# A change to a kernel

A Trainium2 kernel in raw Bass. Each change is traced through the code before it is run; then its result is given, and at the end why.

## The inputs

From the reference program:

~~~python
kernel_name = 'mk_seq_postln_d1_jaxref_r8_047b36'
_drawn_inputs = setup_inputs
def setup_inputs(seed: int=0):
    np.random.seed(seed)
    _w = jnp.asarray
    def _L0_attn_setup():
        import jax, jax.numpy as jnp
        import numpy as np
        B, T, C = (4, 256, 128)
        NH = 16
        HS = C // NH
        key = jax.random.key(seed)
        k1, k2, k3, k4, k5 = jax.random.split(key, 5)
        s_in = 1.0 / np.sqrt(C)
        x = jax.random.normal(k1, (B, T, C), dtype=jnp.float32)
        w_attn = jax.random.normal(k2, (C, 3 * C), dtype=jnp.float32) * s_in
        b_attn = jnp.zeros((3 * C,), dtype=jnp.float32)
        w_proj = jax.random.normal(k3, (C, C), dtype=jnp.float32) * s_in
        b_proj = jnp.zeros((C,), dtype=jnp.float32)
        return {'x': x, 'w_attn': w_attn, 'b_attn': b_attn, 'w_proj': w_proj, 'b_proj': b_proj}
    _L0_attn_in = _L0_attn_setup()
    def _L0_ffn_setup():
        import jax, jax.numpy as jnp
        import numpy as np
        DIM = 128
        def _reference_tuple_inner(x, W_r, W_k, W_v, mu_r, mu_k):
            B, T, C = x.shape
            x_prev = jnp.concatenate([jnp.zeros((B, 1, C), x.dtype), x[:, :-1, :]], axis=1)
            xr = mu_r * x + (1.0 - mu_r) * x_prev
            xk = mu_k * x + (1.0 - mu_k) * x_prev
            r = jax.nn.sigmoid(jnp.einsum('btc,dc->btd', xr, W_r))
            k = jnp.einsum('btc,dc->btd', xk, W_k)
            k_act = jnp.square(jax.nn.relu(k))
            out = r * jnp.einsum('btc,dc->btd', k_act, W_v)
            new_state = x[:, -1, :]
            return (out, new_state)
        key = jax.random.key(seed)
        ks = jax.random.split(key, 6)
        B, T, C = (8, 256, DIM)
        x = jax.random.normal(ks[0], (B, T, C), dtype=jnp.float32)
        s = 1.0 / np.sqrt(C)
        W_r = jax.random.uniform(ks[1], (C, C), jnp.float32, -s, s)
        W_k = jax.random.uniform(ks[2], (C, C), jnp.float32, -s, s)
        W_v = jax.random.uniform(ks[3], (C, C), jnp.float32, -s, s)
        mu_r = jax.random.uniform(ks[4], (C,), jnp.float32)
        mu_k = jax.random.uniform(ks[5], (C,), jnp.float32)
        return {'x': x, 'W_r': W_r, 'W_k': W_k, 'W_v': W_v, 'mu_r': mu_r, 'mu_k': mu_k}
    _L0_ffn_in = _L0_ffn_setup()
    _d = {'L0_attn_x': _L0_attn_in['x'], 'L0_attn_w_attn': _L0_attn_in['w_attn'], 'L0_attn_b_attn': _L0_attn_in['b_attn'], 'L0_attn_w_proj': _L0_attn_in['w_proj'], 'L0_attn_b_proj': _L0_attn_in['b_proj'], 'L0_ffn_W_r': _L0_ffn_in['W_r'], 'L0_ffn_W_k': _L0_ffn_in['W_k'], 'L0_ffn_W_v': _L0_ffn_in['W_v'], 'L0_ffn_mu_r': _L0_ffn_in['mu_r'], 'L0_ffn_mu_k': _L0_ffn_in['mu_k']}
    _x0 = _d['L0_attn_x']
    _d['L0_attn_x'] = jax.random.normal(jax.random.fold_in(jax.random.key(seed), 1), (8, 512, 128), dtype=_x0.dtype)
    del _x0
    return _d
def setup_inputs(seed=0):
    import zlib
    import numpy as np
    out = dict(_drawn_inputs(seed))
    spreads = {'L0_attn_b_attn': (0.0, 0.1), 'L0_attn_b_proj': (0.0, 0.1)}
    factors = {'L0_ffn_W_r': 3.02, 'L0_ffn_mu_r': 6.064}
    for name, (base, spread) in spreads.items():
        noise = np.random.default_rng([zlib.crc32(name.encode()), seed]).standard_normal(out[name].shape)
        drawn = base * np.exp(spread * noise) if base else spread * noise
        out[name] = jnp.asarray(drawn.astype(out[name].dtype))
    for name, factor in factors.items():
        out[name] = (out[name] * factor).astype(out[name].dtype)
    return out
~~~

## The kernel

This version passes the check below. Parts that the changes do not touch are left out, as marked.

~~~python
from contextlib import ExitStack
import concourse.bass as bass
from concourse import mybir
F32 = mybir.dt.float32
BF16 = mybir.dt.bfloat16
U32 = mybir.dt.uint32
ALU = mybir.AluOpType
ACT = mybir.ActivationFunctionType
AX_X = mybir.AxisListType.X
P = 128
NB, T, C = 8, 512, 128
NH = 16
HD = C // NH
NT = T // P
HG = 4
SLOTS = NH // HG
SCALE = float(HD) ** -0.5
EPS = 1e-5
LOWEST = -3.4e38
MASKED = -1e30
Q_PARTS = (0, 0, 0, 1, 1, 2)
K_PARTS = (0, 1, 2, 0, 1, 0)
MAX_ROW = len(Q_PARTS) * HD
PAIRS = SLOTS // 2
VW = 32
PCOL = (0, 512, 1024, 896)
# ... lines 27 to 29 left out
EX_FILLS = [[(2 * p + h, t) for h, t in fill] for p in range(HG // 2) for fill in EX_PAIR]
MX_FILLS = [[(2 * p + h, t) for h, t in fill] for p in range(HG // 2) for fill in MX_PAIR]
EX_UNITS, MX_UNITS = len(EX_FILLS), len(MX_FILLS)
# ... lines 33 to 52 stand in the diff
        n[SHARED_BANK[name]] += 1
        at[-1, name] = n[SHARED_BANK[name]]
    for b in range(NB):
        for name in SHARED_ORDER:
            prev_missing = b == 0 and name in ("Y1", "ynT", "proj", "x1T", "kT", "r", "kv")
# ... lines 58 to 63 left out
        at[NB, name] = n[SHARED_BANK[name]]
    return at
SHARED_USES = shared_uses()
LOOP_FROM, LOOP_TO = 2, 6
# ... lines 68 to 70 left out
    first = SHARED_USES[LOOP_FROM, name]
    per = SHARED_USES[LOOP_FROM + 1, name] - first
    return (b - LOOP_FROM) * per + first
def wait(eng, sem, value):
    if not isinstance(value, int) or value > 0:
        eng.wait_ge(sem, value)
# ... lines 77 to 80 left out
def block_kernel(nc, x, w_attn, b_attn, w_proj, b_proj, W_r, W_k, W_v, mu_r, mu_k, out):
    with ExitStack() as ctx:
        def sb(name, shape, dt=F32):
            return ctx.enter_context(nc.sbuf_tensor(name, shape, dt))
        def sem(name):
            return ctx.enter_context(nc.semaphore(name))
        ident = sb("ident", [P, P])
# ... lines 88 to 91 left out
        zero_b = sb("zero_b", [2 * NH, T], BF16)
# ... lines 93 to 95 left out
        w_o = sb("w_o", [P, C])
        w_ffn = sb("w_ffn", [P, 3, C])
        w_ffnT = sb("w_ffnT", [P, 3, C])
# ... lines 99 to 104 left out
        mu = [sb(f"mu{i}", [P, 1]) for i in range(2)]
        mu_rest = [sb(f"mu_rest{i}", [P, 1]) for i in range(2)]
        exponent = sb("exponent", [P, NT])
        x_in = [sb(f"x_in{i}", [P, NT, C]) for i in range(2)]
        x_res = [sb(f"x_res{i}", [P, NT, C]) for i in range(2)]
        xT = sb("xT", [P, T])
        q_part = sb("q_part", [P, 3, T], BF16)
        k_part = sb("k_part", [P, 3, T], BF16)
        q_rest = sb("q_rest", [P, T])
        k_rest = sb("k_rest", [P, T])
        q_st = [sb(f"q_st{i}", [P, NH, T], BF16) for i in range(2)]
        k_st = [sb(f"k_st{i}", [P, NH, T], BF16) for i in range(2)]
        vals = [sb(f"vals{i}", [P, NT, NH, VW]) for i in range(2)]
        yn = sb("yn", [P, NT, C])
        ynT = sb("ynT", [P, T])
        h1 = sb("h1", [P, NT, C])
        x1 = sb("x1", [P, NT, C])
        mix_cur = [sb(f"mix_cur{i}", [P, T]) for i in range(2)]
        mix_prev = [sb(f"mix_prev{i}", [P, T]) for i in range(2)]
        mixT = [sb(f"mixT{i}", [P, T]) for i in range(2)]
        gate = sb("gate", [P, NT, C])
        relu = sb("relu", [P, T])
        kact = sb("kact", [P, T])
        gated = sb("gated", [P, NT, C])
        h2 = sb("h2", [P, NT, C])
        o_sb = sb("o_sb", [P, NT, C])
        stats = [sb(f"stats{i}", [P, NT, 6]) for i in range(2)]
        mv = [sb(f"mv{i}", [P, NT, 2]) for i in range(2)]
        var_eps = [sb(f"var_eps{i}", [P, NT]) for i in range(2)]
        rstd = [sb(f"rstd{i}", [P, NT]) for i in range(2)]
# ... lines 135 to 140 left out
        rden = sb("rden", [P, NT, HG, 2])
        def bank_of(name):
            return ctx.enter_context(nc.psum_tensor(name, [P, T], F32))
        mx_ps = [bank_of(f"mx_ps{i}") for i in range(MX_BANKS)]
        ex_ps = [bank_of(f"ex_ps{i}") for i in range(EX_BANKS)]
        pv_ps = bank_of("pv_ps")
# ... lines 147 to 153 left out
        consts_v = sem("consts_v")
        ones_stacked = [sem(f"ones_stacked{i}") for i in range(2)]
        q_stacked, k_stacked = sem("q_stacked"), sem("k_stacked")
# ... lines 157 to 161 left out
        pv_done, yT_done, rden_done = sem("pv_done"), sem("yT_done"), sem("rden_done")
# ... lines 163 to 165 left out
        mid = [sem("q_mid"), sem("k_mid")]
        low = [sem("q_low"), sem("k_low")]
        xres_ready = sem("xres_ready")
        bn = [sem("bn1"), sem("bn2")]
        mean_var = [sem("mean_var1"), sem("mean_var2")]
        var_ready = [sem("var_ready1"), sem("var_ready2")]
        rstd_ready = [sem("rstd_ready1"), sem("rstd_ready2")]
        x1_done, o_done, h2_done = sem("x1_done"), sem("o_done"), sem("h2_done")
# ... lines 174 to 179 stand in the diff
        Q_DMAS = 16 * (len(Q_PARTS) + 1)
        K_DMAS = 16 * len(K_PARTS)
        def fixed(b):
            return isinstance(b, int)
        def has_prev(b):
            return not fixed(b) or b >= 1
        def has_next(b):
            return not fixed(b) or b <= NB - 2
        def exists(b, g):
            return not fixed(b) or 0 <= SLOTS * b + g < NB * SLOTS
        def over_sequences(eng, body):
# ... lines 191 to 195 left out
            for b in range(LOOP_TO, NB):
                body(b, b % 2)
        def wait_full(eng, name, b):
            i = SHARED_BANK[name]
            wait(eng, sh_full[i], shared_use(name, b))
# ... lines 201 to 219 stand in the diff
                sp.dma_start(q_st[par][MAX_ROW:MAX_ROW + 2, first::SLOTS, :],
                             m_rows[:, :]).then_inc(rows_stacked, 16)
            def store(b):
                wait(sp, o_done, b * NT + NT)
                sp.dma_start(out_d[b], o_sb[:, :, :]).then_inc(stored, 16)
# ... lines 225 to 230 left out
            for w, wd in enumerate((W_r, W_k, W_v)):
                sp.dma_start(w_ffn[:, w, :], wd).then_inc(w_loaded, 16)
            sp.dma_start(w_o[:, :], w_proj).then_inc(w_loaded, 16)
            sp.dma_start(b_v[:, :], b_attn[2 * C:3 * C].rearrange("(p a) -> p a", a=1)).then_inc(vecs_loaded, 16)
            sp.dma_start(b_o[:, :], b_proj.partition_broadcast(P)).then_inc(vecs_loaded, 16)
            for i, m in enumerate((mu_r, mu_k)):
# ... lines 237 to 250 stand in the diff
                    if g == 0:
                        if not fixed(b) or b >= 2:
                            wait_read(sp, "proj", b - 1)
                        sp.dma_start(x_res[par][:, :, :], x_d[b]).then_inc(xres_loaded[par], 16)
                    if exists(b, g + 1):
# ... lines 256 to 263 left out
                    elif g == 1 and has_next(b):
                        for which in range(2):
                            stack(which, 2, b + 1, 1 - par)
                    if g == 2 and (not fixed(b) or b >= 2):
                        store(b - 2)
                    if g == 3 and (not fixed(b) or b + 2 < NB):
                        wait_read(sp, "xT", b - 1)
# ... lines 271 to 278 stand in the diff
            def bank(name, b):
                i = SHARED_BANK[name]
                wait(pe, sh_read[i], shared_use(name, b) - 1)
                return sh_ps[i], sh_full[i]
            def transpose4(name, b, src):
                ps, full = bank(name, b)
                for t in range(NT):
                    last = pe.transpose(ps[:, t * P:(t + 1) * P], src(t), ident[:, :])
                last.then_inc(full, 1)
            def product4(name, b, lhs, rhs):
                ps, full = bank(name, b)
                for t in range(NT):
                    last = mm(ps[:, t * P:(t + 1) * P], lhs[:, t * P:(t + 1) * P], rhs, start=True, stop=True)
# ... lines 292 to 354 left out
            def attention_transposed(step_b):
                wait_read(pe, "Y1", step_b)
                transpose4("ynT", step_b, lambda t: yn[:, t, :])
            def project(step_b):
                wait_read(pe, "ynT", step_b)
                product4("proj", step_b, ynT, w_o[:, :])
            def x1_transposed(step_b, b):
                wait(pe, x1_done, b * NT + NT)
                transpose4("x1T", step_b, lambda t: x1[:, t, :])
            def ffn_in(step_b, b):
                wait(pe, mixed, b * 2 + 1)
                product("kT", step_b, w_ffnT[:, 1, :], mixT[1][:, :])
            def ffn_gate(step_b, b):
                wait(pe, mixed, b * 2 + 2)
                product4("r", step_b, mixT[0], w_ffnT[:, 0, :])
            def ffn_out(step_b, b):
                wait(pe, kact_done, b + 1)
                product4("kv", step_b, kact, w_ffnT[:, 2, :])
# ... lines 373 to 378 left out
            pe.wait_ge(w_loaded, 64)
            ps, full = bank("wT", -1)
# ... lines 381 to 387 stand in the diff
            pe.wait_ge(ones_stacked[0], 16)
            for u in range(MX_UNITS):
# ... lines 390 to 395 left out
            def body(b, par):
                for g in range(SLOTS):
                    for step in range(STEPS):
# ... lines 399 to 405 left out
                        if step in PV_AT and exists(b, g - 1):
                            if g:
# ... lines 408 to 452 stand in the diff
                ps, read = wait_full(act, name, b)
                act.activation(dst, ps[0:dst.shape[0], 0:cols], ACT.Copy).then_inc(read, 1)
            def exps(b, g, u):
                if u == 0:
                    wait(act, pv_done, b * SLOTS + (g - 1))
                wait(act, ex_full, b * (SLOTS * EX_UNITS) + (g * EX_UNITS + u + 1))
                src = ex_ps[u % EX_BANKS][:, :]
                (h, t), *more = EX_FILLS[u]
                if (h + 1, t) in more:
                    src = src.rearrange("p (h q) -> p h q", h=2)
                    dst = probs[g % 2][:, h:h + 2, PCOL[t]:PCOL[t] + T - t * P]
# ... lines 464 to 469 left out
            def sums(b, j):
                wait(act, pv_done, b * SLOTS + (2 * j + 2))
                if j == 1:
                    wait_full(act, "Y0", b)
                elif has_prev(b):
                    wait_full(act, "Y1", b)
                act.activation(yT[:, :], pv_ps[:, :], ACT.Copy).then_inc(yT_done, 1)
            q_and_k = (("q", q_part, q_rest, b_q), ("k", k_part, k_rest, b_k))
            def highs(i, step_b, b):
                name, part, _, bias = q_and_k[i]
                wait(act, (q_stacked, k_stacked)[i], b * (Q_DMAS, K_DMAS)[i])
                ps, _ = wait_full(act, name, step_b)
                act.activation(part[:, 0, :], ps[:, :], ACT.Identity, bias=bias[:, 0:1]).then_inc(high[i], 1)
            def mids(i, step_b, b):
                name, part, rest, _ = q_and_k[i]
                wait_read(act, name, step_b)
                act.activation(part[:, 1, :], rest[:, :], ACT.Copy).then_inc(mid[i], 1)
# ... lines 487 to 503 left out
            def rectify(step_b):
                ps, read = wait_full(act, "kT", step_b)
                act.activation(relu[:, :], ps[:, :], ACT.Relu).then_inc(read, 1)
            def gates(step_b):
                ps, read = wait_full(act, "r", step_b)
                act.activation(gate[:, :, :], ps[:, :].rearrange("p (t c) -> p t c", t=NT), ACT.Tanh, scale=0.5
                               ).then_inc(read, 1)
# ... lines 511 to 514 left out
            mids(0, -1, 0)
            mids(1, -1, 0)
            act.wait_ge(consts_g, 12)
            values(-1, 0, 0)
# ... lines 519 to 562 stand in the diff
                filled = b * (SLOTS * MX_UNITS) + (g * MX_UNITS + u + 1)
                (h, t), *more = MX_FILLS[u]
# ... lines 565 to 572 left out
                src = mx_ps[u % MX_BANKS][:, 0:n * heads].rearrange("p (h k) -> p h k", h=heads)
# ... lines 574 to 582 left out
            def rests(i, step_b, b):
                name, part, rest, bias = (("q", q_part, q_rest, b_q), ("k", k_part, k_rest, b_k))[i]
                wait(dve, high[i], b + 1)
                wait(dve, low[i], b)
                ps, read = wait_full(dve, name, step_b)
                dve.scalar_tensor_tensor(out=rest[:, :], in0=ps[:, :], scalar=bias[:, 0:1], in1=part[:, 0, :],
                                         op0=ALU.add, op1=ALU.subtract).then_inc(read, 1)
            def normalise(name, step_b, b, j):
# ... lines 591 to 593 left out
                dve.reciprocal(r, y[:, :, 2 * HD:2 * HD + 2]).then_inc(rden_done, 1)
                wait(dve, rden_done, b * PAIRS + (j + 1))
                if j == 0 and has_prev(b):
                    wait_full(dve, "ynT", step_b)
# ... lines 598 to 613 stand in the diff
                wait(dve, xres_ready, b + 1)
                wait(dve, x1_done, b * NT)
# ... lines 616 to 648 stand in the diff
                dve.tensor_scalar(mu_rest[i][:, :], mu[i][:, :], -1.0, 1.0, ALU.mult, ALU.add).then_inc(consts_v, 1)
            dve.wait_ge(b_qk_loaded, 32)
            rests(0, -1, 0)
            rests(1, -1, 0)
            dve.memset(q_st[1][:, :, :].bitcast(U32), 0).then_inc(consts_v, 1)
# ... lines 654 to 660 left out
            def body(b, par):
                for g in range(SLOTS):
                    for step in range(STEPS):
                        if exists(b, g + 2):
                            if g < 2:
# ... lines 666 to 690 stand in the diff
                        else:
# ... lines 692 to 705 stand in the diff
                wait_apart(pool, exp_done, b * (SLOTS * EX_UNITS) + (g * EX_UNITS + 5 * pair + 5), passed_g)
                for t in range(NT):
# ... lines 708 to 717 stand in the diff
                                   b_out[:, :].unsqueeze(1).to_broadcast([P, NT, C]), ALU.add).then_inc(xres_ready, 1)
            def deviations(i, b):
                wait(pool, mean_var[i], b * NT + NT)
                wait_apart(pool, (x1_done, o_done)[i], b * NT, passed_g)
# ... lines 722 to 734 stand in the diff
                    pool.memset(dst[:, :, s, 2 * HD + s:2 * HD + s + 1], 1.0).then_inc(consts_g, 1)
            def squares(step_b):
                wait_read(pool, "kT", step_b)
                pool.tensor_tensor(kact[:, :], relu[:, :], relu[:, :], ALU.mult).then_inc(kact_done, 1)
# ... lines 739 to 755 left out
            pool.affine_select(out=mask_wide[:, T - P:T], in_=mask_wide[:, T - P:T], compare_op=ALU.is_ge,
                               fill=MASKED, base=0, pattern=[[-1, P]], channel_multiplier=1).then_inc(mask_ready, 1)
# ... lines 758 to 764 stand in the diff
            ones_column(1)
            pool.memset(exponent[:, :], -0.5).then_inc(consts_g, 1)
            for i in range(2):
# ... lines 768 to 795 stand in the diff
    import numpy as _np
# ... lines 797 to 810 left out
~~~

## The check

Each version is built for the chip and then run in the instruction-level simulator with its race detector on. The run must end, and the outputs must be finite and agree with the reference within bounds. A version can fail by a data race, a semaphore race, a deadlock, NaN or inf, wrong values, a read of memory that it has not written, or a refusal by the build. The simulator fills memory that was never written with NaN and refuses most reads of bytes that still belong to an earlier tile.

## Change 1, to the kernel above

~~~diff
--- before.py
+++ after.py
@@ -33,20 +33,25 @@
 STEPS = MX_UNITS
 EX_AT = {p * len(MX_PAIR) + i: p * len(EX_PAIR) + i for p in range(HG // 2) for i in range(len(EX_PAIR))}
 PV_AT = {2: 0, 4: 1, 6: 2, 8: 3}
+PE_AT = {"maxT0": 2, "maxT1": 15, "maxT2": 26, "maxT3": 39, "xT": 3, "q": 7, "k": 9, "v": 22, "Y0": 35,
+         "Y1": 12, "ynT": 16, "proj": 20, "x1T": 30, "kT": 38, "r": 41, "kv": 44}
+ACT_AT = {"maxT0": 3, "maxT1": 16, "maxT2": 27, "maxT3": 40, "xT": 5, "q": 8, "k": 12, "q_mid": 13, "k_mid": 15,
+          "v": 23, "sums0": 33, "sums1": 10, "ynT": 18, "share0": 31, "share1": 32, "share2": 34, "share3": 36,
+          "kT": 39, "r": 42}
+DVE_AT = {"Y0": 37, "Y1": 14, "q": 10, "k": 13, "add1": 21, "stats1": 22, "stats1b": 23, "aggregates1": 24,
+          "norm1": 27, "norm1b": 28, "gated": 45, "add2": 45, "stats2": 46, "stats2b": 47, "aggregates2": 0,
+          "norm2": 3, "norm2b": 4}
+POOL_AT = {"deviations2": 0, "residual": 0, "q_low": 3, "k_low": 3, "deviations1": 6, "mix1": 7, "mix0": 9,
+           "squares": 9}
 MX_BANKS = 3
 EX_BANKS = 2
 def head_of(g, h):
     return h * SLOTS + g
-SHARED_ORDER = (
-    "maxT0 xT q k Y1 "
-    "ynT maxT1 proj "
-    "x1T maxT2 v Y0 kT "
-    "r maxT3 kv"
-).split()
+SHARED_ORDER = sorted(PE_AT, key=PE_AT.get)
 HEAD_ORDER = "xT q k v wT bp maxT3".split()
-TAIL_ORDER = "Y1 ynT proj x1T kT r kv".split()
-SHARED_BANK = dict.fromkeys("maxT0 q Y1 maxT1 x1T Y0 r kv wT".split(), 0) | \
-    dict.fromkeys("xT k ynT proj maxT2 v kT maxT3 bp".split(), 1)
+TAIL_ORDER = ["Y1"]
+SHARED_BANK = dict.fromkeys("maxT0 q Y1 maxT1 proj maxT2 Y0 maxT3 kv wT".split(), 0) | \
+    dict.fromkeys("xT k ynT v x1T kT r bp".split(), 1)
 def shared_uses():
     n, at = [0, 0], {}
     for name in HEAD_ORDER:
@@ -174,6 +179,11 @@
         key_shares, mixed = sem("key_shares"), sem("mixed")
         kact_done = sem("kact_done")
         stored = sem("stored")
+        yn_half, ynT_half, proj_half = sem("yn_half"), sem("ynT_half"), sem("proj_half")
+        ynT_copied, h1_half, x1T_half = sem("ynT_copied"), sem("h1_half"), sem("x1T_half")
+        prev_half, mixed_half, kT_half = sem("prev_half"), sem("mixed_half"), sem("kT_half")
+        kact_half, r_half, gate_half = sem("kact_half"), sem("r_half"), sem("gate_half")
+        kv_half, gated_half, h2_half = sem("kv_half"), sem("gated_half"), sem("h2_half")
         passed_v, passed_g, passed_s = sem("passed_v"), sem("passed_g"), sem("passed_s")
         x_d = x.rearrange("b (t p) c -> b p t c", p=P)
         out_d = out.rearrange("b (t p) c -> b p t c", p=P)
@@ -201,19 +211,25 @@
             return sh_ps[i], sh_read[i]
         def wait_read(eng, name, b):
             wait(eng, sh_read[SHARED_BANK[name]], shared_use(name, b))
+        ynT_ps, proj_ps, x1T_ps = mx_ps
+        kT_ps, kv_ps = ex_ps
+        r_ps = pv_ps
+        HALF = T // 2
+        half_tiles = lambda half: range(half * NT // 2, (half + 1) * NT // 2)
+        half_cols = lambda half: slice(half * HALF, (half + 1) * HALF)
         block = ctx.enter_context(nc.Block())
         @block.sync
         def _(sp):
             def stack(which, part, b, par):
                 if part == 0:
                     wait_apart(sp, exp_done, (b - 1) * (SLOTS * EX_UNITS), passed_s)
+                if which == 0 and part == 0:
+                    sp.dma_start(q_st[par][MAX_ROW:MAX_ROW + 2, :, :], zero_b[:, :]).then_inc(q_stacked, 16)
                 st, part_of, sem_of = ((q_st[par], q_part, q_stacked), (k_st[par], k_part, k_stacked))[which]
                 wait(sp, (high, mid, low)[part][which], b + 1)
                 for band, band_part in enumerate((Q_PARTS, K_PARTS)[which]):
                     if band_part == part:
                         sp.dma_start(st[band * HD:(band + 1) * HD, :, :], part_of[:, part, :]).then_inc(sem_of, 16)
-                if which == 0 and part == 0:
-                    sp.dma_start(st[MAX_ROW:MAX_ROW + 2, :, :], zero_b[:, :]).then_inc(q_stacked, 16)
             def stack_maxima(b, par, g, step_b, name):
                 wait_read(sp, name, step_b)
                 first = head_of(g, 0)
@@ -237,14 +253,14 @@
                 sp.dma_start(mu[i][:, :], m.rearrange("(p a) -> p a", a=1)).then_inc(vecs_loaded, 16)
             sp.wait_ge(consts_g, 5)
             sp.dma_start(k_st[0][MAX_ROW:MAX_ROW + 2, :, :], neg_one[:, :]).then_inc(ones_stacked[0], 16)
-            sp.wait_ge(consts_v, 1)
+            sp.wait_ge(consts_v, 4)
             for part in range(3):
                 for which in range(2):
                     stack(which, part, 0, 0)
             sp.dma_start(x_in[1][:, :, :], x_d[1]).then_inc(xin_loaded[1], 16)
             sp.wait_ge(consts_g, 13)
             sp.dma_start(k_st[1][MAX_ROW:MAX_ROW + 2, :, :], neg_one[:, :]).then_inc(ones_stacked[1], 16)
-            sp.wait_ge(consts_v, 7)
+            sp.wait_ge(consts_v, 8)
             stack_maxima(0, 0, 0, -1, "maxT3")
             def body(b, par):
                 for g in range(SLOTS):
@@ -271,8 +287,12 @@
                         sp.dma_start(x_in[par][:, :, :], x_d[b + 2]).then_inc(xin_loaded[par], 16)
             over_sequences(sp, body)
             store(NB - 2)
-            store(NB - 1)
-            sp.wait_ge(stored, 16 * NB)
+            for half in range(2):
+                tiles = half_tiles(half)
+                sp.wait_ge(o_done, (NB - 1) * NT + tiles.stop)
+                sp.dma_start(out_d[NB - 1][:, tiles.start:tiles.stop, :], o_sb[:, tiles.start:tiles.stop, :]
+                             ).then_inc(stored, 16)
+            sp.wait_ge(stored, 16 * (NB + 1))
         @block.tensor
         def _(pe):
             mm = pe.matmul
@@ -381,7 +401,7 @@
             for w in range(3):
                 last = pe.transpose(ps[:, w * P:(w + 1) * P], w_ffn[:, w, :], ident[:, :])
             last.then_inc(full, 1)
-            pe.wait_ge(consts_v, 4)
+            pe.wait_ge(consts_v, 5)
             ps, full = bank("bp", -1)
             mm(ps[:, 0:C], b_v_wide[:, :], w_o[:, :], start=True, stop=True).then_inc(full, 1)
             pe.wait_ge(consts_g, 9)
@@ -408,45 +428,69 @@
                                 weighted_values(b, par, g - 1, PV_AT[step])
                             else:
                                 weighted_values(b - 1, 1 - par, SLOTS - 1, PV_AT[step])
-                        if step == 3 and exists(b, g + 1):
+                        at = g * STEPS + step
+                        if at == PE_AT[f"maxT{g}"] and exists(b, g + 1):
                             max_transposed(f"maxT{g}", b, b, g + 1)
-                        if (g, step) == (2, 10):
+                        if at == PE_AT["Y0"]:
                             back_to_rows("Y0", b, b, 0)
                         if has_next(b):
-                            if (g, step) == (0, 4):
+                            if at == PE_AT["xT"]:
                                 x_transposed(b, b + 1, 1 - par)
-                            elif (g, step) == (0, 6):
+                            if at == PE_AT["q"]:
                                 queries(b)
-                            elif (g, step) == (0, 8):
+                            if at == PE_AT["k"]:
                                 keys(b)
-                            elif (g, step) == (2, 7):
+                            if at == PE_AT["v"]:
                                 values(b)
                         if has_prev(b):
-                            if (g, step) == (0, 10):
+                            if at == PE_AT["Y1"]:
                                 back_to_rows("Y1", b, b - 1, 1)
-                            elif (g, step) == (1, 1):
+                            if at == PE_AT["ynT"]:
                                 attention_transposed(b)
-                            elif (g, step) == (1, 4):
+                            if at == PE_AT["proj"]:
                                 project(b)
-                            elif (g, step) == (2, 2):
+                            if at == PE_AT["x1T"]:
                                 x1_transposed(b, b - 1)
-                            elif (g, step) == (2, 11):
+                            if at == PE_AT["kT"]:
                                 ffn_in(b, b - 1)
-                            elif (g, step) == (3, 1):
+                            if at == PE_AT["r"]:
                                 ffn_gate(b, b - 1)
-                            elif (g, step) == (3, 5):
+                            if at == PE_AT["kv"]:
                                 ffn_out(b, b - 1)
             over_sequences(pe, body)
             last_b = NB - 1
             for t in range(NT):
                 weighted_values(last_b, last_b % 2, SLOTS - 1, t)
             back_to_rows("Y1", NB, last_b, 1)
-            attention_transposed(NB)
-            project(NB)
-            x1_transposed(NB, last_b)
-            ffn_in(NB, last_b)
-            ffn_gate(NB, last_b)
-            ffn_out(NB, last_b)
+            for half in range(2):
+                pe.wait_ge(yn_half, half + 1)
+                for t in half_tiles(half):
+                    last = pe.transpose(ynT_ps[:, t * P:(t + 1) * P], yn[:, t, :], ident[:, :])
+                last.then_inc(ynT_half, 1)
+            for half in range(2):
+                pe.wait_ge(ynT_copied, half + 1)
+                for t in half_tiles(half):
+                    last = mm(proj_ps[:, t * P:(t + 1) * P], ynT[:, t * P:(t + 1) * P], w_o[:, :], start=True, stop=True)
+                last.then_inc(proj_half, 1)
+            for half in range(2):
+                pe.wait_ge(x1_done, last_b * NT + half_tiles(half).stop)
+                for t in half_tiles(half):
+                    last = pe.transpose(x1T_ps[:, t * P:(t + 1) * P], x1[:, t, :], ident[:, :])
+                last.then_inc(x1T_half, 1)
+            for half in range(2):
+                cols = half_cols(half)
+                pe.wait_ge(mixed_half, 2 * half + 1)
+                mm(kT_ps[:, cols], w_ffnT[:, 1, :], mixT[1][:, cols], start=True, stop=True).then_inc(kT_half, 1)
+                pe.wait_ge(mixed_half, 2 * half + 2)
+                for t in half_tiles(half):
+                    last = mm(r_ps[:, t * P:(t + 1) * P], mixT[0][:, t * P:(t + 1) * P], w_ffnT[:, 0, :],
+                              start=True, stop=True)
+                last.then_inc(r_half, 1)
+                pe.wait_ge(kact_half, half + 1)
+                for t in half_tiles(half):
+                    last = mm(kv_ps[:, t * P:(t + 1) * P], kact[:, t * P:(t + 1) * P], w_ffnT[:, 2, :],
+                              start=True, stop=True)
+                last.then_inc(kv_half, 1)
         @block.scalar
         def _(act):
             def copy(name, b, dst, cols=T):
@@ -519,44 +563,58 @@
             copy("wT", -1, w_ffnT[:, :, :].rearrange("p w c -> p (w c)"), 3 * C)
             max_rows("maxT3", -1, 0)
             act.wait_ge(consts_g, 16)
-            act.wait_ge(consts_v, 6)
+            act.wait_ge(consts_v, 7)
             def body(b, par):
                 for g in range(SLOTS):
                     for step in range(STEPS):
                         if step in EX_AT:
                             exps(b, g, EX_AT[step])
-                        if step == 4 and exists(b, g + 1):
+                        at = g * STEPS + step
+                        if at == ACT_AT[f"maxT{g}"] and exists(b, g + 1):
                             max_rows(f"maxT{g}", b, b * SLOTS + (g + 1))
-                        if (g, step) == (2, 9):
+                        if at == ACT_AT["sums0"]:
                             sums(b, 0)
+                        if at == ACT_AT["sums1"] and has_prev(b):
+                            sums(b - 1, 1)
                         if has_next(b):
-                            if (g, step) == (0, 5):
+                            if at == ACT_AT["xT"]:
                                 copy("xT", b, xT[:, :])
-                            elif (g, step) in ((0, 7), (0, 9)):
-                                highs((step - 7) // 2, b, b + 1)
-                            elif (g, step) in ((0, 10), (1, 1)):
-                                mids(g, b, b + 1)
-                            elif (g, step) == (2, 8):
+                            for i, name in enumerate(("q", "k")):
+                                if at == ACT_AT[name]:
+                                    highs(i, b, b + 1)
+                                if at == ACT_AT[f"{name}_mid"]:
+                                    mids(i, b, b + 1)
+                            if at == ACT_AT["v"]:
                                 values(b, b + 1, 1 - par)
                         if has_prev(b):
-                            if (g, step) == (0, 9):
-                                sums(b - 1, 1)
-                            elif (g, step) == (1, 2):
+                            if at == ACT_AT["ynT"]:
                                 copy("ynT", b, ynT[:, :])
-                            elif g == 2 and step in (3, 5, 6, 7):
-                                share((3, 5, 6, 7).index(step), b, b - 1)
-                            elif (g, step) == (3, 0):
+                            for i in range(4):
+                                if at == ACT_AT[f"share{i}"]:
+                                    share(i, b, b - 1)
+                            if at == ACT_AT["kT"]:
                                 rectify(b)
-                            elif (g, step) == (3, 2):
+                            if at == ACT_AT["r"]:
                                 gates(b)
             over_sequences(act, body)
             last_b = NB - 1
             sums(last_b, 1)
-            copy("ynT", NB, ynT[:, :])
-            for i in range(4):
-                share(i, NB, last_b)
-            rectify(NB)
-            gates(NB)
+            for half in range(2):
+                cols = half_cols(half)
+                act.wait_ge(ynT_half, half + 1)
+                act.activation(ynT[:, cols], ynT_ps[:, cols], ACT.Copy).then_inc(ynT_copied, 1)
+            for half in range(2):
+                first = max(half * HALF, 1)
+                act.wait_ge(x1T_half, half + 1)
+                for i in (1, 0):
+                    act.activation(mix_prev[i][:, first:(half + 1) * HALF], x1T_ps[:, first - 1:(half + 1) * HALF - 1],
+                                   ACT.Copy, scale=mu_rest[i][:, 0:1]).then_inc(prev_half, 1)
+            for half in range(2):
+                tiles = half_tiles(half)
+                act.wait_ge(r_half, half + 1)
+                act.activation(gate[:, tiles.start:tiles.stop, :],
+                               r_ps[:, half_cols(half)].rearrange("p (t c) -> p t c", c=C), ACT.Tanh, scale=0.5
+                               ).then_inc(gate_half, 1)
         @block.vector
         def _(dve):
             def reduce_maxima(b, g, u):
@@ -598,16 +656,17 @@
                 dst = yn[:, :, :].rearrange("p t (h g d) -> p (t h) g d", h=HG, d=HD)[:, :, 2 * j:2 * j + 2, :]
                 dve.tensor_tensor(dst, y[:, :, 0:2 * HD].rearrange("p i (s d) -> p i s d", s=2),
                                   r.unsqueeze(3).to_broadcast([P, NT * HG, 2, HD]), ALU.mult).then_inc(read, 1)
-            def statistics(i, b, src):
+            def statistics(i, b, src, tiles):
+                for t in tiles:
+                    dve.bn_stats(stats[i][:, t, :], src[:, t, :]).then_inc(bn[i], 1)
+            def aggregates(i, b):
                 wait(dve, rstd_ready[i], b)
-                for t in range(NT):
-                    dve.bn_stats(stats[i][:, t, :], src[:, t, :]).then_inc(bn[i], 1)
                 wait_apart(dve, bn[i], b * NT + NT, passed_v)
                 for t in range(NT):
                     dve.bn_aggr(mv[i][:, t, :], stats[i][:, t, :]).then_inc(mean_var[i], 1)
-            def normed(i, b, src, dst, done):
+            def normed(i, b, src, dst, done, tiles):
                 wait(dve, rstd_ready[i], b + 1)
-                for t in range(NT):
+                for t in tiles:
                     dve.tensor_scalar(dst[:, t, :], src[:, t, :], mv[i][:, t, 0:1], rstd[i][:, t:t + 1],
                                       ALU.subtract, ALU.mult).then_inc(done, 1)
             def attention_added(step_b, b, par):
@@ -616,33 +675,39 @@
                 ps, read = wait_full(dve, "proj", step_b)
                 dve.tensor_tensor(h1[:, :, :], ps[:, :].rearrange("p (t c) -> p t c", t=NT), x_res[par][:, :, :],
                                   ALU.add).then_inc(read, 1)
-            def attention_statistics(step_b, b):
+            def attention_statistics(step_b, b, tiles=range(NT)):
                 wait_read(dve, "proj", step_b)
-                statistics(0, b, h1)
-            def attention_normed(step_b, b):
+                statistics(0, b, h1, tiles)
+            def attention_aggregates(b):
+                aggregates(0, b)
+            def attention_normed(step_b, b, tiles=range(NT)):
                 wait(dve, h2_done, b)
-                normed(0, b, h1, x1, x1_done)
-            def ffn_added(step_b, b):
+                normed(0, b, h1, x1, x1_done, tiles)
+            def ffn_gated(step_b, b):
                 wait(dve, o_done, b * NT)
                 ps, read = wait_full(dve, "kv", step_b)
                 wait_read(dve, "r", step_b)
                 dve.scalar_tensor_tensor(out=gated[:, :, :], in0=gate[:, :, :], scalar=1.0,
                                          in1=ps[:, :].rearrange("p (t c) -> p t c", t=NT),
                                          op0=ALU.add, op1=ALU.mult).then_inc(read, 1)
+            def ffn_added(step_b, b):
                 wait_read(dve, "kv", step_b)
                 dve.scalar_tensor_tensor(out=h2[:, :, :], in0=gated[:, :, :], scalar=0.5, in1=x1[:, :, :],
                                          op0=ALU.mult, op1=ALU.add).then_inc(h2_done, 1)
-            def ffn_statistics(b):
+            def ffn_statistics(b, tiles=range(NT)):
                 wait(dve, h2_done, b + 1)
-                statistics(1, b, h2)
-            def ffn_normed(b):
+                statistics(1, b, h2, tiles)
+            def ffn_aggregates(b):
+                aggregates(1, b)
+            def ffn_normed(b, tiles=range(NT)):
                 wait(dve, stored, b * 16)
-                normed(1, b, h2, o_sb, o_done)
-            dve.memset(q_st[0][:, :, :].bitcast(U32), 0).then_inc(consts_v, 1)
+                normed(1, b, h2, o_sb, o_done, tiles)
+            dve.memset(q_st[0][:, 0:NH // 2, :].bitcast(U32), 0).then_inc(consts_v, 1)
             dve.wait_ge(w_in_loaded, 16)
             for i, w in enumerate((w_q, w_k)):
                 dve.tensor_copy(w[:, :].rearrange("p (d h) -> p d h", d=HD),
                                 w_in[:, i * C:(i + 1) * C].rearrange("p (h d) -> p d h", d=HD)).then_inc(consts_v, 1)
+            dve.memset(q_st[0][:, NH // 2:NH, :].bitcast(U32), 0).then_inc(consts_v, 1)
             dve.wait_ge(vecs_loaded, 64)
             dve.tensor_copy(b_v_wide[:, :], b_v[:, 0:1].to_broadcast([P, P])).then_inc(consts_v, 1)
             for i in range(2):
@@ -666,25 +731,43 @@
                                 reduce_maxima(b, g + 2, step)
                             else:
                                 reduce_maxima(b + 1, g - 2, step)
-                        if (g, step) == (2, 11):
+                        at = g * STEPS + step
+                        if at == DVE_AT["Y0"]:
                             normalise("Y0", b, b, 0)
-                        if has_next(b) and (g, step) in ((0, 8), (0, 10)):
-                            rests((step - 8) // 2, b, b + 1)
-                        if (g, step) == (0, 3) and (not fixed(b) or b >= 2):
-                            ffn_normed(b - 2)
+                        if has_next(b):
+                            for i, name in enumerate(("q", "k")):
+                                if at == DVE_AT[name]:
+                                    rests(i, b, b + 1)
+                        if not fixed(b) or b >= 2:
+                            if at == DVE_AT["aggregates2"]:
+                                ffn_aggregates(b - 2)
+                            if at == DVE_AT["norm2"]:
+                                ffn_normed(b - 2, (0, 1))
+                            if at == DVE_AT["norm2b"]:
+                                ffn_normed(b - 2, (2, 3))
                         if has_prev(b):
-                            if (g, step) == (0, 11):
+                            if at == DVE_AT["Y1"]:
                                 normalise("Y1", b, b - 1, 1)
-                            elif (g, step) == (1, 5):
+                            if at == DVE_AT["add1"]:
                                 attention_added(b, b - 1, 1 - par)
-                            elif (g, step) == (1, 6):
-                                attention_statistics(b, b - 1)
-                            elif (g, step) == (2, 0):
-                                attention_normed(b, b - 1)
-                            elif (g, step) == (3, 6):
+                            if at == DVE_AT["stats1"]:
+                                attention_statistics(b, b - 1, (0, 1))
+                            if at == DVE_AT["stats1b"]:
+                                attention_statistics(b, b - 1, (2, 3))
+                            if at == DVE_AT["aggregates1"]:
+                                attention_aggregates(b - 1)
+                            if at == DVE_AT["norm1"]:
+                                attention_normed(b, b - 1, (0, 1))
+                            if at == DVE_AT["norm1b"]:
+                                attention_normed(b, b - 1, (2, 3))
+                            if at == DVE_AT["gated"]:
+                                ffn_gated(b, b - 1)
+                            if at == DVE_AT["add2"]:
                                 ffn_added(b, b - 1)
-                            elif (g, step) == (3, 8):
-                                ffn_statistics(b - 1)
+                            if at == DVE_AT["stats2"]:
+                                ffn_statistics(b - 1, (0, 1))
+                            if at == DVE_AT["stats2b"]:
+                                ffn_statistics(b - 1, (2, 3))
                     if exists(b, g + 2):
                         if g < 2:
                             max_parts(b, g + 2, f"maxT{g}", b)
@@ -692,14 +775,69 @@
                             max_parts(b + 1, g - 2, f"maxT{g}", b)
             over_sequences(dve, body)
             last_b = NB - 1
+            ffn_aggregates(last_b - 1)
             ffn_normed(last_b - 1)
-            normalise("Y1", NB, last_b, 1)
-            attention_added(NB, last_b, last_b % 2)
-            attention_statistics(NB, last_b)
-            attention_normed(NB, last_b)
-            ffn_added(NB, last_b)
-            ffn_statistics(last_b)
-            ffn_normed(last_b)
+            y_ps, _ = wait_full(dve, "Y1", NB)
+            y = y_ps[:, :].rearrange("p (t h w) -> p (t h) w", t=NT, h=HG)
+            rec = rden[:, :, :, :].rearrange("p t h s -> p (t h) s")
+            dve.reciprocal(rec, y[:, :, 2 * HD:2 * HD + 2]).then_inc(rden_done, 1)
+            dve.wait_ge(rden_done, NB * PAIRS)
+            for half in range(2):
+                part = slice(half * NT * HG // 2, (half + 1) * NT * HG // 2)
+                dst = yn[:, :, :].rearrange("p t (h g d) -> p (t h) g d", h=HG, d=HD)[:, part, SLOTS - 2:SLOTS, :]
+                dve.tensor_tensor(dst, y[:, part, 0:2 * HD].rearrange("p i (s d) -> p i s d", s=2),
+                                  rec[:, part, :].unsqueeze(3).to_broadcast([P, NT * HG // 2, 2, HD]), ALU.mult
+                                  ).then_inc(yn_half, 1)
+            def sum_statistics(i, half, total, total_done):
+                tiles = half_tiles(half)
+                dve.wait_ge(total_done, half + 1)
+                for t in tiles:
+                    dve.bn_stats(stats[i][:, t, :], total[:, t, :]).then_inc(bn[i], 1)
+                dve.wait_ge(bn[i], last_b * NT + tiles.stop)
+                for t in tiles:
+                    dve.bn_aggr(mv[i][:, t, :], stats[i][:, t, :]).then_inc(mean_var[i], 1)
+            def half_normed(i, half, total, dst, done):
+                dve.wait_ge(rstd_ready[i], last_b + half + 1)
+                for t in half_tiles(half):
+                    dve.tensor_scalar(dst[:, t, :], total[:, t, :], mv[i][:, t, 0:1], rstd[i][:, t:t + 1],
+                                      ALU.subtract, ALU.mult).then_inc(done, 1)
+            dve.wait_ge(xres_ready, NB)
+            for half in range(2):
+                tiles = half_tiles(half)
+                dve.wait_ge(proj_half, half + 1)
+                dve.tensor_tensor(h1[:, tiles.start:tiles.stop, :],
+                                  proj_ps[:, half_cols(half)].rearrange("p (t c) -> p t c", c=C),
+                                  x_res[last_b % 2][:, tiles.start:tiles.stop, :], ALU.add).then_inc(h1_half, 1)
+                sum_statistics(0, half, h1, h1_half)
+            for half in range(2):
+                half_normed(0, half, h1, x1, x1_done)
+            for half in range(2):
+                for n, i in enumerate((1, 0)):
+                    dve.wait_ge(prev_half, 2 * half + n + 1)
+                    cols = half_cols(half)
+                    dve.scalar_tensor_tensor(out=mixT[i][:, cols], in0=x1T_ps[:, cols], scalar=mu[i][:, 0:1],
+                                             in1=mix_prev[i][:, cols], op0=ALU.mult, op1=ALU.add
+                                             ).then_inc(mixed_half, 1)
+            for half in range(2):
+                cols = half_cols(half)
+                dve.wait_ge(kT_half, half + 1)
+                dve.scalar_tensor_tensor(out=kact[:, cols], in0=kT_ps[:, cols], scalar=0.0, in1=kT_ps[:, cols],
+                                         op0=ALU.max, op1=ALU.mult).then_inc(kact_half, 1)
+            for half in range(2):
+                tiles = half_tiles(half)
+                here = slice(tiles.start, tiles.stop)
+                dve.wait_ge(kv_half, half + 1)
+                dve.wait_ge(gate_half, half + 1)
+                dve.scalar_tensor_tensor(out=gated[:, here, :], in0=gate[:, here, :], scalar=1.0,
+                                         in1=kv_ps[:, half_cols(half)].rearrange("p (t c) -> p t c", c=C),
+                                         op0=ALU.add, op1=ALU.mult).then_inc(gated_half, 1)
+                dve.wait_ge(gated_half, half + 1)
+                dve.scalar_tensor_tensor(out=h2[:, here, :], in0=gated[:, here, :], scalar=0.5, in1=x1[:, here, :],
+                                         op0=ALU.mult, op1=ALU.add).then_inc(h2_half, 1)
+                sum_statistics(1, half, h2, h2_half)
+            dve.wait_ge(stored, 16 * last_b)
+            for half in range(2):
+                half_normed(1, half, h2, o_sb, o_done)
         @block.gpsimd
         def _(pool):
             def zero_behind(b, g, pair):
@@ -708,10 +846,10 @@
                     blocks = probs[g % 2][:, 2 * pair:2 * pair + 2, PCOL[t]:PCOL[t] + P]
                     pool.affine_select(out=blocks, in_=blocks, compare_op=ALU.is_ge, fill=0.0, base=0,
                                        pattern=[[0, 2], [1, P]], channel_multiplier=-1).then_inc(causal, 1)
-            def lows(b):
-                for i, (part, rest) in enumerate(((q_part, q_rest), (k_part, k_rest))):
-                    wait(pool, mid[i], b + 1)
-                    pool.tensor_tensor(part[:, 2, :], rest[:, :], part[:, 1, :], ALU.subtract).then_inc(low[i], 1)
+            def lows(i, b):
+                part, rest = ((q_part, q_rest), (k_part, k_rest))[i]
+                wait(pool, mid[i], b + 1)
+                pool.tensor_tensor(part[:, 2, :], rest[:, :], part[:, 1, :], ALU.subtract).then_inc(low[i], 1)
             def residual_biased(b, par):
                 wait(pool, xres_loaded[par], (b // 2 + 1) * 16 if fixed(b) else (b - par) * 8 + 16)
                 pool.tensor_tensor(x_res[par][:, :, :], x_res[par][:, :, :],
@@ -722,13 +860,14 @@
                 pool.tensor_scalar(var_eps[i][:, :], mv[i][:, :, 1], EPS, None, ALU.add).then_inc(var_ready[i], 1)
                 wait(pool, var_ready[i], b + 1)
                 pool.tensor_tensor(rstd[i][:, :], var_eps[i][:, :], exponent[:, :], ALU.pow).then_inc(rstd_ready[i], 1)
-            def mix(step_b, b):
+            def mix(i, step_b, b):
+                if i == 1:
+                    wait(pool, key_shares, b + 1)
+                else:
+                    wait_read(pool, "x1T", step_b)
                 if has_prev(b):
-                    wait_full(pool, "r", step_b - 1)
-                wait(pool, key_shares, b + 1)
-                pool.tensor_tensor(mixT[1][:, :], mix_cur[1][:, :], mix_prev[1][:, :], ALU.add).then_inc(mixed, 1)
-                wait_read(pool, "x1T", step_b)
-                pool.tensor_tensor(mixT[0][:, :], mix_cur[0][:, :], mix_prev[0][:, :], ALU.add).then_inc(mixed, 1)
+                    wait_full(pool, ("r", "kT")[i], step_b - 1)
+                pool.tensor_tensor(mixT[i][:, :], mix_cur[i][:, :], mix_prev[i][:, :], ALU.add).then_inc(mixed, 1)
             def ones_column(par):
                 dst = vals[par][:, :, :, :].rearrange("p t (i s) w -> p (t i) s w", s=2)
                 for s in range(2):
@@ -758,7 +897,8 @@
             pool.memset(vals[0][:, :, :, :], 0.0).then_inc(consts_g, 1)
             pool.wait_ge(consts_g, 10)
             ones_column(0)
-            lows(0)
+            lows(0, 0)
+            lows(1, 0)
             pool.memset(k_st[1][:, :, :].bitcast(U32), 0).then_inc(consts_g, 1)
             pool.memset(vals[1][:, :, :, :], 0.0).then_inc(consts_g, 1)
             pool.wait_ge(consts_g, 14)
@@ -768,28 +908,45 @@
                 pool.memset(mix_prev[i][:, 0:1], 0.0).then_inc(consts_g, 1)
             pool.wait_ge(consts_g, 19)
             wait_read(pool, "bp", -1)
+            def others(b, par, at):
+                if at == POOL_AT["deviations2"] and (not fixed(b) or b >= 2):
+                    deviations(1, b - 2)
+                if at == POOL_AT["residual"]:
+                    residual_biased(b, par)
+                if has_next(b):
+                    if at == POOL_AT["q_low"]:
+                        lows(0, b + 1)
+                    if at == POOL_AT["k_low"]:
+                        lows(1, b + 1)
+                if has_prev(b):
+                    if at == POOL_AT["deviations1"]:
+                        deviations(0, b - 1)
+                    if at == POOL_AT["mix1"]:
+                        mix(1, b, b - 1)
+                    if at == POOL_AT["mix0"]:
+                        mix(0, b, b - 1)
+                    if at == POOL_AT["squares"]:
+                        squares(b)
             def body(b, par):
                 for g in range(SLOTS):
-                    if g == 0:
-                        residual_biased(b, par)
-                    elif g == 1 and has_next(b):
-                        lows(b + 1)
-                    elif (g, has_prev(b)) == (3, True):
-                        squares(b)
+                    others(b, par, 3 * g)
                     zero_behind(b, g, 0)
-                    if (g, has_prev(b)) == (1, True):
-                        deviations(0, b - 1)
-                    elif (g, has_prev(b)) == (2, True):
-                        mix(b, b - 1)
-                    elif (g, has_prev(b)) == (3, True):
-                        deviations(1, b - 1)
+                    others(b, par, 3 * g + 1)
                     zero_behind(b, g, 1)
+                    others(b, par, 3 * g + 2)
             over_sequences(pool, body)
             last_b = NB - 1
-            deviations(0, last_b)
-            mix(NB, last_b)
-            squares(NB)
-            deviations(1, last_b)
+            deviations(1, last_b - 1)
+            for i in range(2):
+                for half in range(2):
+                    tiles = half_tiles(half)
+                    here = slice(tiles.start, tiles.stop)
+                    pool.wait_ge(mean_var[i], last_b * NT + tiles.stop)
+                    pool.tensor_scalar(var_eps[i][:, here], mv[i][:, here, 1], EPS, None, ALU.add
+                                       ).then_inc(var_ready[i], 1)
+                    pool.wait_ge(var_ready[i], last_b + half + 1)
+                    pool.tensor_tensor(rstd[i][:, here], var_eps[i][:, here], exponent[:, here], ALU.pow
+                                       ).then_inc(rstd_ready[i], 1)
 _INS = ["L0_attn_x", "L0_attn_w_attn", "L0_attn_b_attn", "L0_attn_w_proj", "L0_attn_b_proj",
         "L0_ffn_W_r", "L0_ffn_W_k", "L0_ffn_W_v", "L0_ffn_mu_r", "L0_ffn_mu_k"]
 def kernel(**inputs):
~~~

### Trace

1. The hunks in order.
 - Tables: `PE_AT`, `ACT_AT`, `DVE_AT` and `POOL_AT` are new. `SHARED_ORDER` is sorted from `PE_AT`, `TAIL_ORDER` is `["Y1"]`, and `SHARED_BANK` moves proj, maxT2 and maxT3 to bank 0 and x1T and r to bank 1.
 - Fifteen `*_half`/`ynT_copied` semaphores are added. The mx, ex and pv banks get tail names.
 - SP: the `zero_b` DMA comes first in `stack`; the `consts_v` waits become 4 and 8; the last store is split in two.
 - PE: steps come from the table, a `consts_v` wait becomes 5, and the tail is in halves.
 - ACT: steps come from the table, a `consts_v` wait becomes 7, and the tail is in halves.
 - DVE: statistics and aggregates are split, gating and adding are split, the q_st[0] memset is split, and the tail is in halves.
 - Pool: `lows(i, b)`, `mix(i, ...)`, `others`, and a tail in halves.

2. Shared order. Sorted by `PE_AT`: maxT0 2, xT 3, q 7, k 9, Y1 12, maxT1 15, ynT 16, proj 20, v 22, maxT2 26, x1T 30, Y0 35, kT 38, maxT3 39, r 41, kv 44. Bank 0 has nine uses per sequence and bank 1 seven. No two PE steps are equal, and the max steps 2, 15, 26 and 39 lie in g = 0, 1, 2 and 3, with twelve steps to a group. The numbering matches the PE issue order.

3. Does any bank wait close a cycle? Bank 0 readers: maxT0 ACT 3, q DVE 10, Y1 DVE 14, maxT1 ACT 16, proj DVE 21, maxT2 ACT 27, Y0 DVE 37, maxT3 ACT 40, kv DVE 45. Each comes before the next bank 0 write. Bank 1 readers: xT ACT 5, k DVE 13, ynT ACT 18, v ACT 23, x1T ACT 36, kT ACT 39, r ACT 42; these also precede the next write. Pool squares at 9 (start of g=3) waits for ACT 39. PE 38 needs the g=2 causal work and mix1, which Pool has already done. No cycle appears in the printed lines.

4. `mix`: `wait_full(pool, ("r", "kT")[i], step_b - 1)` gives kT for i=1, the reader of mixT[1], and r for i=0, the reader of mixT[0]. Pool reaches mix1 at 7 and mix0 at 9, so `mixed` reaches 2b+1 and then 2b+2, as `ffn_in` and `ffn_gate` expect.

5. `statistics` no longer waits for `rstd_ready`. Could bn_stats overwrite stats that bn_aggr still reads? The previous sequence's `normed` waited `rstd_ready[i] >= b+1`, which Pool raises after `mean_var` is complete. For i=0 that is DVE 27, before the next 22; for i=1 it is DVE 3, before 46. Closed. `aggregates2` at 0 for b-2 follows stats2 at 46 and 47 of the prior step, and deviations2 at Pool 0 feeds norm2 at 3.

6. `consts_v` increments: first memset 1, w_q 2, w_k 3, second memset 4, b_v_wide 5, mu_rest 6 and 7, q_st[1] 8. The waits 4, 5, 7 and 8 agree.

7. Early zero DMA: can its +16 stand in for a missing part of the sequence before? For b'=1 the exp wait has value 0, but SP first passes `stack_maxima(0, 0, 0, -1, "maxT3")`, which waits for a read of maxima made from sequence 0's full stack. Later, the exp wait for all of b'-2 follows the PE scores of b'-1, which need all 48 rows. The PE wait itself is left out. On what is printed, this closes.

8. Last store: two DMAs give 16*9 = 144, the SP value. DVE's `stored >= 112` comes before both are issued, since they need `o_done` 30 and 32.

9. Tail bank ownership. `ynT_ps` is mx_ps[0], whose last DVE read precedes `yn_half`. ex_ps and pv_ps were last read by ACT before the copies that lead to `mixed_half`. Handing the banks over is sound.

10. Tail, inside one bank. `bank_of` makes [128, 512] F32, which is 2048 bytes per partition, exactly one bank. PE runs `pe.wait_ge(yn_half, half + 1)`, transposes into ynT_ps columns 0:256 and raises `ynT_half` to 1. On its second trip it waits only for `yn_half` 2, a DVE increment, and writes columns 256:512. ACT meanwhile waits `ynT_half, half + 1` = 1 and reads `ynT_ps[:, cols]`, columns 0:256. Does PE wait for `ynT_copied` before that second trip? Its first such wait stands in the following loop, before proj. So nothing orders ACT's read of half 0 against PE's write of half 1. The bytes differ, but the bank and all four quadrants are the same. The Trainium skill's PSUM page says two engines on one bank and quadrant at once collide even at disjoint columns, and asks for a guard per bank.

11. The same pattern recurs.
 - proj_ps: DVE adds half 0 after `proj_half` 1, while PE waits only for `ynT_copied` 2 before writing half 1.
 - x1T_ps: both x1T halves depend on `x1_done`, so PE may write half 1 while ACT reads half 0. DVE's half 0 read, after `prev_half` 2, is unordered with ACT's half 1 read.
 - kT_ps: half 1 is written after PE waited `kact_half` 1, so it is ordered with DVE's half 0 read.
 - r_ps: nothing on PE waits for `gate_half`, so ACT's Tanh of half 0 is unordered with the half 1 product.
 - kv_ps: DVE's half 0 read is likewise unordered with the half 1 product.

12. Operands of the new kact line: `in0=kT_ps[:, cols], scalar=0.0, in1=kT_ps[:, cols]`. Both tensor inputs are in PSUM. The PSUM page allows a VectorE instruction one tensor input from PSUM; with two, the chip reads the second as zeros and reports no error. kact would then be 0 for sequence 7, giving wrong values. A builder that enforces the rule would refuse it earlier; nothing printed shows such a check, and the page describes a silent run.

13. Other tail numbers. `rstd_ready[i]` is awaited at last_b+1 and last_b+2, and Pool gives 8 and 9. `prev_half` 1 to 4 comes in order i=1, 0, 1, 0 on both sides. `first - 1` handles the one-token shift, with column 0 already zeroed. `x1_done` 30 and 32 match the NT counts.

14. Weighing. The steady part holds. The tail shares banks between engines without ordering, first at ynT_ps (step 10), on ordinary timing as soon as the second half of yn is ready. The double PSUM input (step 12) comes later in the run, but would come first if the build checks it. The forecast is a data race by PSUM bank conflict, with a build refusal as the main alternative.

Verdict before the run: it fails with a data race (chance of passing: 17 in 100).

### Result

The version was refused by the build.

~~~text
AssertionError: scalar_tensor_tensor: in0 and in1 cannot both be in PSUM; an instruction reads at most one non-scalar input from PSUM (copy one to SBUF first)
  line 965, in kernel: block_kernel(nc, *args)
  line 618, in block_kernel: @block.vector
  line 824, in _: dve.scalar_tensor_tensor(out=kact[:, cols], in0=kT_ps[:, cols], scalar=0.0, in1=kT_ps[:, cols],
~~~

## Trying a fix

Step 12 found this fault: the message's line 824 is its new kact line, where `in0` and `in1` are both `kT_ps[:, cols]`, against the one PSUM input allowed. The builder enforces the rule. No other printed line has two PSUM inputs.

~~~diff
--- before.py
+++ after.py
@@ -184,4 +184,5 @@
         prev_half, mixed_half, kT_half = sem("prev_half"), sem("mixed_half"), sem("kT_half")
         kact_half, r_half, gate_half = sem("kact_half"), sem("r_half"), sem("gate_half")
+        relu_half = sem("relu_half")
         kv_half, gated_half, h2_half = sem("kv_half"), sem("gated_half"), sem("h2_half")
         passed_v, passed_g, passed_s = sem("passed_v"), sem("passed_g"), sem("passed_s")
@@ -822,6 +823,7 @@
                 cols = half_cols(half)
                 dve.wait_ge(kT_half, half + 1)
-                dve.scalar_tensor_tensor(out=kact[:, cols], in0=kT_ps[:, cols], scalar=0.0, in1=kT_ps[:, cols],
-                                         op0=ALU.max, op1=ALU.mult).then_inc(kact_half, 1)
+                dve.tensor_scalar(relu[:, cols], kT_ps[:, cols], 0.0, None, ALU.max).then_inc(relu_half, 1)
+                dve.wait_ge(relu_half, half + 1)
+                dve.tensor_tensor(kact[:, cols], relu[:, cols], relu[:, cols], ALU.mult).then_inc(kact_half, 1)
             for half in range(2):
                 tiles = half_tiles(half)
~~~

`tensor_scalar` now reads PSUM once, and the square reads only `relu` in SBUF after `relu_half` 1 or 2. Pool's last read of `relu` precedes `kact_done`, PE's kv product and `kT_half`, so reuse is ordered. PE's second kT product still follows `kact_half` 1. One semaphore is added. The risk that remains is the bank sharing of steps 10 and 11, which the refusal hid; it keeps the odds near even. Chance of passing: 52 in 100.

The patched version failed with a data race.

~~~text
PsumBankConflict: PSUM bank conflict (core 0): Activation READ(mx_ps0) and the earlier PE WRITE(mx_ps0) both use PSUM bank 0, partitions 0-31, and nothing orders them: the earlier instruction is PE instruction #2219 and engine Activation is only synchronized with PE instructions through #2217. Two engines may not access one 2048-byte PSUM bank within the same 32-partition quadrant at the same time, reads included and whether or not their bytes overlap (here partitions 0-127 on PE and 0-127 on Activation): the bank is one single-ported RAM per partition and the hardware does not arbitrate. On trn2 the NEFF runs to completion and NRT reports TRAINIUM_NC_ERROR_TYPE_PSUM_COLLISION (NRT_EXEC_COMPLETED_WITH_ERR, code 1004), a colliding read can return corrupted data and a colliding Activation or DVE write is mostly dropped; measured for every pairing of a PE write, an Activation read or write and a DVE read or write in one block, clean across quadrants and across banks. Order the two with a semaphore wait, or put them on different banks. (neuron-cc's scheduler fences such pairs, in a pass 
~~~

### A second try, on top of the first

The first fault is gone: the run reaches the tail and shows the bank sharing of step 10. The message, cut at its end, names Activation's read of `mx_ps0` and the earlier PE write #2219; Activation is synchronized only through #2217. PE writes `ynT_ps` half 1 after `yn_half` 2, without waiting for the copy of half 0. Step 11's places share the slip: `proj_ps`, `x1T_ps`, `r_ps` and `kv_ps`. PE must therefore wait for half 0's reader: `ynT_copied`, `h1_half`, `mixed_half` 2, `gate_half` and `gated_half`. Within one `x1T_ps` half, DVE's i=1 read after `prev_half` 1 also meets Activation's i=0 read, so DVE must wait for both increments. Waits keep the halves; all eight banks are already in use, likely, counting the left-out shared pair.

~~~diff
--- before.py
+++ after.py
@@ -466,4 +466,5 @@
             for half in range(2):
                 pe.wait_ge(yn_half, half + 1)
+                wait(pe, ynT_copied, half)
                 for t in half_tiles(half):
                     last = pe.transpose(ynT_ps[:, t * P:(t + 1) * P], yn[:, t, :], ident[:, :])
@@ -471,4 +472,5 @@
             for half in range(2):
                 pe.wait_ge(ynT_copied, half + 1)
+                wait(pe, h1_half, half)
                 for t in half_tiles(half):
                     last = mm(proj_ps[:, t * P:(t + 1) * P], ynT[:, t * P:(t + 1) * P], w_o[:, :], start=True, stop=True)
@@ -476,4 +478,5 @@
             for half in range(2):
                 pe.wait_ge(x1_done, last_b * NT + half_tiles(half).stop)
+                wait(pe, mixed_half, 2 * half)
                 for t in half_tiles(half):
                     last = pe.transpose(x1T_ps[:, t * P:(t + 1) * P], x1[:, t, :], ident[:, :])
@@ -484,4 +487,5 @@
                 mm(kT_ps[:, cols], w_ffnT[:, 1, :], mixT[1][:, cols], start=True, stop=True).then_inc(kT_half, 1)
                 pe.wait_ge(mixed_half, 2 * half + 2)
+                wait(pe, gate_half, half)
                 for t in half_tiles(half):
                     last = mm(r_ps[:, t * P:(t + 1) * P], mixT[0][:, t * P:(t + 1) * P], w_ffnT[:, 0, :],
@@ -489,4 +493,5 @@
                 last.then_inc(r_half, 1)
                 pe.wait_ge(kact_half, half + 1)
+                wait(pe, gated_half, half)
                 for t in half_tiles(half):
                     last = mm(kv_ps[:, t * P:(t + 1) * P], kact[:, t * P:(t + 1) * P], w_ffnT[:, 2, :],
@@ -815,5 +820,5 @@
             for half in range(2):
                 for n, i in enumerate((1, 0)):
-                    dve.wait_ge(prev_half, 2 * half + n + 1)
+                    dve.wait_ge(prev_half, 2 * half + 2)
                     cols = half_cols(half)
                     dve.scalar_tensor_tensor(out=mixT[i][:, cols], in0=x1T_ps[:, cols], scalar=mu[i][:, 0:1],
~~~

Each second PE half now follows the read of the first. `x1T_ps` runs PE, Activation, DVE, then the same again, because `x1T_half` 2 follows `mixed_half` 2. No wait closes a cycle: half 0's readers need only half 0's products, and DVE's gating of half 0 follows `kT_half` 2, which PE raises before the `gated_half` wait. `kT_ps` was already ordered. A later fault could still be hidden, but the printed tail counts agree. Chance of passing: 85 in 100.

The patched version passed the check.

The run confirms the two patches together; no run tested a wait alone, and nothing ran on a chip. They cure both faults, giving up overlap of PE's second halves with reads of the first, and of DVE's i=1 read of an `x1T_ps` half with Activation's i=0 read of it. "PE must" is too strong: halves in separate, already drained banks would do. That all eight banks are in use guesses at left-out lines. "half 0's readers need only half 0's products" is false: DVE reads `x1T_ps` half 0 after `half_normed` of half 1. No cycle follows.

## Why change 1 failed

A VectorE instruction may take at most one tensor input from PSUM, by the Trainium skill's PSUM page and the build's own assertion. Before the change, and still in the steady body, `rectify` reads PSUM once into `relu`, and `squares` works in SBUF.

The second fault has another rule: two engines' accesses to one bank and quadrant need an order, reads included, even when their bytes differ. Before the change the tail wrote each whole product before its reader was released.

On a chip. The build refuses this version, so no program exists and nothing reaches a chip.

The trace in hindsight. Step 12 quoted the right line and the right rule, but gave little weight to a refusal by the build because "nothing printed shows such a check". Step 14 then ranked the bank conflict first. The check described includes a refusal by the build, which comes before any race can be observed, so two operands naming `kT_ps` should have come first.

Steps 10 and 11 describe a second fault, which the refusal hid and the second run showed at `ynT_ps`. Their other places were not shown one by one; the patched version orders them too. Step 11 understated `x1T_ps`: DVE's first read needed only `prev_half` 1, so it was also unordered with ACT's i=0 read of the same half.

To carry over. Count the non-scalar PSUM inputs of every VectorE instruction that a change adds or alters, above all where it fuses two instructions and an operand moves from an SBUF copy to its PSUM source. A legality fault of that kind ranks ahead of any race, since the build meets it first. It does not remove the race: when a product is split in halves within one bank and quadrant, order the write of a half and the other engine's read of the half before, either one first, or put the halves in different banks. Reads of one bank and quadrant by two engines need an order as well.
